# A change to a kernel

A Trainium2 kernel in raw Bass. Each change is traced through the code before it is run; then its result is given, and at the end why.

## The inputs

From the reference program:

~~~python
kernel_name = 'mk_recurrent_d4_jaxref_r8_984bf0'
~~~

The reference program's inputs, by name, type and shape:

~~~text
L0_attn_x: float32 [1, 2048, 128]
L0_attn_Wq: float32 [128, 128]
L0_attn_bq: float32 [128]
L0_attn_Wk: float32 [128, 128]
L0_attn_bk: float32 [128]
L0_attn_Wv: float32 [128, 128]
L0_attn_bv: float32 [128]
L0_attn_Wo: float32 [128, 128]
L0_attn_bo: float32 [128]
L0_ffn_weight: float32 [128, 128]
L0_ffn_aux_weight1: float32 [128, 128]
L0_ffn_aux_weight2: float32 [128, 128]
L0_ffn_bias: float32 [128]
L1_attn_Wq: float32 [128, 128]
L1_attn_bq: float32 [128]
L1_attn_Wk: float32 [128, 128]
L1_attn_bk: float32 [128]
L1_attn_Wv: float32 [128, 128]
L1_attn_bv: float32 [128]
L1_ffn_router_weight: float32 [32, 128]
L1_ffn_e_score_bias: float32 [32]
L1_ffn_gate_up_proj: float32 [32, 128, 128]
L1_ffn_down_proj: float32 [32, 128, 64]
L1_ffn_shared_gate_w: float32 [128, 128]
L1_ffn_shared_up_w: float32 [128, 128]
L1_ffn_shared_down_w: float32 [128, 128]
L2_attn_W_qkv: float32 [384, 128]
L2_attn_b_qkv: float32 [384]
L2_ffn_Wg: float32 [128, 24]
L2_ffn_W1: float32 [24, 128, 512]
L2_ffn_b1: float32 [24, 512]
L2_ffn_W2: float32 [24, 512, 128]
L2_ffn_b2: float32 [24, 128]
L2_ffn_ln_hid_w: float32 [4, 512]
L2_ffn_ln_hid_b: float32 [4, 512]
L2_ffn_ln_out_w: float32 [128]
L2_ffn_ln_out_b: float32 [128]
L3_attn_qw: float32 [128, 128]
L3_attn_kw: float32 [128, 128]
L3_attn_vw: float32 [128, 128]
L3_attn_ow: float32 [128, 128]
L3_ffn_Wr: float32 [128, 8]
L3_ffn_br: float32 [8]
L3_ffn_W1: float32 [8, 128, 512]
L3_ffn_b1: float32 [8, 512]
L3_ffn_W2: float32 [8, 512, 128]
L3_ffn_b2: float32 [8, 128]
~~~

## The kernel

This version passes the check below. Parts that the changes do not touch are left out, as marked.

~~~python
from contextlib import ExitStack
import concourse.bass as bass
import numpy as np
from concourse import mybir
F32, BF16, I32 = mybir.dt.float32, mybir.dt.bfloat16, mybir.dt.int32
ALU, ACT, AX = mybir.AluOpType, mybir.ActivationFunctionType, mybir.AxisListType
T = 2048
D = 128
P = 128
NT = T // P
BLK = 512
NB = T // BLK
TPB = BLK // P
HEADS = 16
HD = D // HEADS
PARTS = 3
STK = PARTS * PARTS * HD
VW = 32
# ... lines 19 to 28 left out
        self.engine, self.sem, self.n = engine, sem, 0
# ... lines 30 to 33 left out
class Stage:
# ... lines 35 to 43 left out
    def sb(self, name, shape, dt=F32):
        return self.ctx.enter_context(self.nc.sbuf_tensor(f"{self.tag}_{name}", list(shape), dt))
    def ps(self, name, shape, dt=F32):
        return self.ctx.enter_context(self.nc.psum_tensor(f"{self.tag}_{name}", list(shape), dt))
    def sem(self, name):
        sem = self.nc.alloc_semaphore(f"{self.tag}_{name}")
# ... lines 50 to 56 left out
    for _ in range(3):
# ... lines 58 to 84 left out
def norm(nc, K, layer, loads=()):
    with Stage(nc, f"norm{layer}") as S:
        stats, mv = K.stats, S.sb("mv", [P, NT, 2])
        var, rstd, tmp = S.sb("var", [P, NT]), S.sb("rstd", [P, NT]), S.sb("tmp", [P, NT])
        pT = S.ps("pT", [P, 2, BLK])
        order, normed, turned, kept = (S.sem(n) for n in ("order", "normed", "turned", "kept"))
        block = S.block()
        @block.sync
        def _(sp):
            for dst, src, sem in loads:
                sp.dma_start(dst, src).then_inc(sem, 16)
        @block.scalar
        def _(act):
            for c in range(NB):
                act.wait_ge(turned, c + 1)
                act.activation(K.xnT[:, c * BLK:(c + 1) * BLK], pT[:, c % 2, :], ACT.Copy).then_inc(kept, 1)
        @block.vector
        def _(dve):
            chain = Chain(dve, order)
            if layer == 0:
                for t in range(NT):
                    last = dve.bn_stats(stats[:, t, :], K.x[:, t, :])
                chain(last)
            for t in range(NT):
                last = dve.bn_aggr(mv[:, t, :], stats[:, t, :])
            chain(last)
            chain(dve.tensor_scalar(var[:, :], mv[:, :, 1], LN_EPS, None, ALU.add))
            rsqrt(dve, chain, rstd[:, :], var[:, :], tmp[:, :])
            for t in range(NT):
                dve.tensor_scalar(K.xn[:, t, :], K.x[:, t, :], mv[:, t, 0:1], rstd[:, t:t + 1],
                                  ALU.subtract, ALU.mult).then_inc(normed, 1)
        @block.tensor
        def _(pe):
            for t in range(NT):
                if t % TPB == 0 and t >= 2 * TPB:
                    pe.wait_ge(kept, t // TPB - 1)
                pe.wait_ge(normed, t + 1)
                mm = pe.transpose(pT[:, t // TPB % 2, t % TPB * P:(t % TPB + 1) * P], K.xn[:, t, :], K.ident[:, :])
                if t % TPB == TPB - 1:
                    mm.then_inc(turned, 1)
class Top1Routing:
    def __init__(self, nc, K, S, logits_bank, places_bank):
        E, SH = L3_E, [P, NT, L3_E]
        self.K = K
        self.raw, self.shifted, self.gates, self.hit, self.cand, self.chosen, self.base, self.count, self.through = (
            S.sb(n, SH) for n in ("raw", "shifted", "gates", "hit", "cand", "chosen", "base", "count", "through"))
        self.ones_of = S.sb("ones_of", SH, BF16)
        self.none, self.total, self.idx, self.slot = (S.sb(n, [P, NT]) for n in ("none", "total", "idx", "slot"))
        self.fills, self.tiles_of, self.end, self.start = (
            S.sb("fills", [P, E, NT]), S.sb("tiles_of", [P, E]), S.sb("end", [P, E]), S.sb("start", [P, E]))
        self.behind, self.expert = S.sb("behind", [P, L3_TILES, E]), S.sb("expert", [P, L3_TILES])
        self.routed, self.exp_ready, self.exped, self.order, self.picked, self.located, self.counted = (
            S.sem(f"route_{n}") for n in ("routed", "exp_ready", "exped", "order", "picked", "located", "counted"))
# ... lines 138 to 156 left out
    def dve_step(self, dve, i):
        K, E, SH = self.K, L3_E, [P, NT, L3_E]
# ... lines 159 to 186 left out
        if i == 3:
            dve.wait_ge(self.located, 1)
            chain(dve.tensor_copy(self.count[:, :, :], self.counts))
            for e in range(E):
                last = dve.tensor_tensor_scan(self.through[:, :, e], self.count[:, :, e], self.none[:, :], 0.0,
# ... lines 192 to 218 left out
def head_projections(nc, K, layer, wq, wk, wv, bq=None, bk=None, bv=None, rope=None, loads=()):
    with Stage(nc, f"proj{layer}") as S:
# ... lines 221 to 223 left out
        parts = [[S.sb(f"part{w}{a}", [P, T], BF16) for a in range(PARTS)] for w in range(2)]
# ... lines 225 to 230 left out
        (projected, vproj, taken, vkept, scaled_q, order, whole, hi, r1, mid, lo, stored) = (
            S.sem(n) for n in ("projected", "vproj", "taken", "vkept", "scaled_q", "order", "whole", "hi", "r1", "mid",
# ... lines 233 to 241 left out
        def _(sp):
            if rope:
                sp.wait_ge(K.rope_loaded, 32)
            for dst, src, sem in loads:
                sp.dma_start(dst, src).then_inc(sem, 16)
            for w in range(2):
                for a, done in enumerate((hi, mid, lo)):
                    sp.wait_ge(done, NB * (w + 1))
                    sp.dma_start(K.parts[w][:, a, :, :], parts[w][a][:, :]).then_inc(stored, 16)
            sp.wait_ge(stored, 16 * 2 * PARTS)
        @block.tensor
        def _(pe):
# ... lines 254 to 256 left out
            for n in range(N):
                w, b = divmod(n, NB)
                cols = slice(b * BLK, (b + 1) * BLK)
# ... lines 260 to 283 left out
        def _(act):
# ... lines 285 to 291 left out
            for n in range(N + 1):
                w, b = divmod(n, NB)
                cols = slice(b * BLK, (b + 1) * BLK)
                if n < N and not rope:
# ... lines 296 to 298 left out
                    act.activation(full[:, n % 4, :], pq[:, n % 4, :], ACT.Identity, bias=(bias[:, :], bk)[w],
                                   scale=scale if w == 0 else 1.0).then_inc(taken, 1)
                if n < N:
                    act.wait_ge(whole, n + 1)
                    act.activation(parts[w][0][:, cols], full[:, n % 4, :], ACT.Copy).then_inc(hi, 1)
# ... lines 304 to 310 left out
            if rope:
                for c in range(NB):
                    act.wait_ge(vproj, c + 1)
                    act.activation(*v_block(c), ACT.Copy).then_inc(vkept, 1)
        @block.vector
        def _(dve):
            chain = Chain(dve, order)
            dve.wait_ge(K.weights_loaded, WEIGHT_LOADS)
            if rope:
                dve.wait_ge(K.rope_loaded, 32)
            def turn(n):
                w, b = divmod(n, NB)
                cols = slice(b * BLK, (b + 1) * BLK)
                dve.wait_ge(projected, n + 1)
                chain(dve.tensor_tensor(swp[:, n % 2, :], ps_swap[:, n % 2, :], rope[3][:, cols], ALU.mult))
                if n >= 4:
                    dve.wait_ge(hi, n - 3)
                chain(dve.tensor_tensor(full[:, n % 4, :], pq[:, n % 4, :], rope[2][:, cols], ALU.mult))
                dve.tensor_tensor(full[:, n % 4, :], full[:, n % 4, :], swp[:, n % 2, :], ALU.add).then_inc(whole, 1)
            if rope:
                turn(0)
            for n in range(N + 1):
                if rope and n + 1 < N:
                    turn(n + 1)
                if n < N:
                    w, b = divmod(n, NB)
                    dve.wait_ge(hi, n + 1)
                    if n >= 4:
                        dve.wait_ge(lo, n - 3)
                    dve.tensor_tensor(rest[:, n % 4, :], full[:, n % 4, :], parts[w][0][:, b * BLK:(b + 1) * BLK],
                                      ALU.subtract).then_inc(r1, 1)
                if n >= 1:
                    w, b = divmod(n - 1, NB)
                    cols = slice(b * BLK, (b + 1) * BLK)
                    dve.wait_ge(mid, n)
                    dve.tensor_tensor(parts[w][2][:, cols], rest[:, (n - 1) % 4, :], parts[w][1][:, cols],
                                      ALU.subtract).then_inc(lo, 1)
                if rope:
                    for i, at in enumerate(ROUTE_AT):
                        if at == n:
                            routing.dve_step(dve, i)
            if not rope:
                for c in range(NB):
                    dve.wait_ge(vproj, c + 1)
                    dst, src = v_block(c)
                    dve.tensor_tensor(dst, src, bv.unsqueeze(1).broadcast_to([P, TPB, D]), ALU.add).then_inc(vkept, 1)
def causal_plan(causal):
# ... lines 358 to 405 stand in the diff
                               "used", "ot_kept", "zeroed"))
        v_preset = S.sem("v_preset")
        ones_set = [S.sem(f"ones_set{i}") for i in range(ROUND)]
# ... lines 409 to 415 stand in the diff
            with engine.Fori(start // ROUND, LOOPED // ROUND) as p:
                for c in range(ROUND):
                    one_head(p, c)
            for h in range(LOOPED, HEADS):
# ... lines 420 to 425 stand in the diff
                h = ROUND * p + c
                for r in range(PARTS):
                    rows = slice(r * PARTS * HD, (r + 1) * PARTS * HD)
                    sp.dma_start(qs[c % ROUND][rows, :], K.parts[0][h].rearrange("a d t -> (a d) t"))\
# ... lines 430 to 452 stand in the diff
        def _(pool):
            def take_v(p, c):
                h = ROUND * p + c
                if not isinstance(h, int) or h >= ROUND:
                    pool.wait_ge(ot_stored[c % ROUND], 16 * NB * (p + c // ROUND))
                pool.tensor_copy(vh[c % ROUND][:, :, 0:HD], K.v[:, :, bass.ds(h * HD, HD)]).then_inc(v_in, 1)
            def one_head(p, c):
                h = ROUND * p + c
                if exists(p, c + 1):
                    pool.wait_ge(used, NT * h + 2)
                    take_v(p, c + 1)
                pool.wait_ge(ot_kept, h + 2)
                for b in range(NB):
                    pool.dma_start(K.head_out[h, :, b * BLK:(b + 1) * BLK], ot[c][b * 32:b * 32 + HD + 1, :])\
                        .then_inc(ot_stored[c], 16)
            for i in range(1, ROUND):
                pool.memset(ks[i][64:96, :], 1.0).then_inc(ones_set[i], 1)
                pool.wait_ge(ones_set[i], 1)
            for i in range(ROUND):
                pool.memset(vh[i][:, :, HD:VW], 0.0).then_inc(zeroed, 1)
            pool.wait_ge(zeroed, ROUND)
            for i in range(ROUND):
                pool.memset(vh[i][:, :, HD:HD + 1], 1.0).then_inc(v_preset, 1)
            pool.wait_ge(v_preset, ROUND)
            take_v(0, 0)
            if scatter:
                scatter.start(pool)
            every_head(pool, one_head, start=ROUND)
            if scatter:
                scatter.finish(pool)
            for c in range(ROUND):
# ... lines 484 to 593 stand in the diff
                dve.wait_ge(splitting, 4 * g + 3)
                dve.tensor_copy(max_parts[:, 1, :], left[:, :]).then_inc(splitting, 1)
                dve.wait_ge(splitting, 4 * g + 4)
                dve.tensor_tensor(max_parts[:, 2, :], left[:, :], max_parts[:, 1, :], ALU.subtract).then_inc(split, 1)
            def one_head(p, c):
                h = ROUND * p + c
# ... lines 600 to 608 stand in the diff
            dve.memset(max_parts[:, PARTS:, :], 0.0)
# ... lines 610 to 619 stand in the diff
        sums, den = S.sb("sums", [P, T]), S.sb("den", [P, T])
        h1, h2 = S.sb("h1", [P, T]), S.sb("h2", [P, T])
        biased = S.sb("biased", [P, NB, TPB, D])
        pH, pR = S.ps("pH", [P, NB, BLK]), S.ps("pR", [P, NB, BLK])
        (loaded, inverted, scaled, ffn, ffn_kept, rows, b_kept, tanhed, gated, order) = (S.sem(n) for n in (
            "loaded", "inverted", "scaled", "ffn", "ffn_kept", "rows", "b_kept", "tanhed", "gated", "order"))
        block = S.block()
        tiles = [slice(c * TPB, (c + 1) * TPB) for c in range(NB)]
        @block.sync
        def _(sp):
            sp.dma_start(den[:, :], K.head_out[:, HD:HD + 1, :].broadcast_to([HEADS, HD, T])).then_inc(loaded, 16)
            sp.wait_ge(loaded, 16)
            sp.dma_start(sums[:, :], K.head_out[:, 0:HD, :]).then_inc(loaded, 16)
            sp.wait_ge(loaded, 32)
        @block.vector
        def _(dve):
            chain = Chain(dve, order)
            def row_of(name):
                return K.row[name][:, :].unsqueeze(1).broadcast_to([P, TPB, D])
            def rows_in(c):
                return pR[:, c, :].rearrange("p (t d) -> p t d", d=D)
            dve.wait_ge(loaded, 16)
            for c in range(NB):
                cols = slice(c * BLK, (c + 1) * BLK)
                dve.reciprocal(den[:, cols], den[:, cols]).then_inc(inverted, 1)
            for c in range(NB):
                dve.wait_ge(rows, c + 1)
                dve.tensor_tensor(biased[:, c], rows_in(c), row_of("L0_ffn_bias"), ALU.add).then_inc(b_kept, 1)
            for c in range(NB):
                cols = slice(c * BLK, (c + 1) * BLK)
                dve.wait_ge(inverted, c + 1)
                dve.wait_ge(loaded, 32)
                dve.tensor_tensor(sums[:, cols], sums[:, cols], den[:, cols], ALU.mult).then_inc(scaled, 1)
            for c in range(NB):
                dve.wait_ge(rows, NB + c + 1)
# ... lines 655 to 674 left out
        def _(pe):
            def to_rows(c, feature_major, w):
# ... lines 677 to 679 left out
                mm.then_inc(rows, 1)
# ... lines 681 to 696 left out
class Top6Routing:
    def __init__(self, nc, K, A, S):
        E = L1_E
        self.K, self.A = K, A
        self.shifted, self.gates, self.score, self.mask, self.hit = (
            S.sb(n, [P, NT, E]) for n in ("shifted", "gates", "score", "mask", "hit"))
        self.mx, self.total = S.sb("mx", [P, NT]), S.sb("total", [P, NT])
        self.top, self.place = S.sb("top", [P, NT, 8]), S.sb("place", [P, NT, 8])
        self.place_u = S.sb("place_u", [P, NT, 8], mybir.dt.uint32)
        self.parts = S.sb("parts", [P, NT, PARTS, E], BF16)
# ... lines 707 to 712 left out
    def make_selection(self, act):
        act.wait_ge(self.sel_in, 16)
        act.activation(self.K.sel[:, :], self.sel_f[:, :], ACT.Copy).then_inc(self.sel_made, 1)
# ... lines 716 to 720 left out
    def pe_turn(self, pe, banks):
        pe.wait_ge(self.split, 1)
# ... lines 723 to 727 left out
    def act_exp(self, act):
        act.wait_ge(self.exp_ready, 1)
        act.activation(self.gates[:, :, :], self.shifted[:, :, :], ACT.Exp).then_inc(self.exped, 1)
# ... lines 731 to 735 left out
    def dve_step(self, dve, i, bank):
        K, E = self.K, L1_E
        shape = [P, NT, E]
        gates, total, mask, hit, parts = self.gates[:, :, :], self.total[:, :], self.mask[:, :, :], self.hit[:, :, :], \
# ... lines 740 to 749 left out
        if i == 1:
            dve.wait_ge(self.exped, 1)
# ... lines 752 to 756 left out
        if i == 2:
            for t in range(NT):
                last = dve.max(self.top[:, t, :], self.score[:, t, :])
            chain(last)
        if i == 3:
            for t in range(NT):
                last = dve.max_index(self.place_u[:, t, :], self.top[:, t, :], self.score[:, t, :])
# ... lines 764 to 779 left out
        if i == 12:
# ... lines 781 to 783 left out
            dve.tensor_tensor(parts[:, :, 2, :], hit, parts[:, :, 1, :], ALU.subtract).then_inc(self.split, 1)
def attention_row_sums(nc, K, A, layer, wq, wk, wv, bq, bk, bv):
    scale = float(np.float32(1.0) / np.sqrt(np.float32(D)))
    with Stage(nc, f"rowsum{layer}") as S:
        qT, kT = S.sb("qT", [P, T]), S.sb("kT", [P, T])
        probs = S.sb("probs", [P, 2, T])
        row_max, neg, zero_neg = S.sb("row_max", [P, NT]), S.sb("neg", [P, NT]), S.sb("zero_neg", [P, NT])
        den, zero_p = K.row_den, K.row_zero
        pS = [S.ps(f"pS{n}", [P, T]) for n in range(2)]
        (projected, kept, vproj, vkept, scored, maxed, exped, order) = (
            S.sem(n) for n in ("projected", "kept", "vproj", "vkept", "scored", "maxed", "exped", "order"))
# ... lines 795 to 803 left out
        def _(pe):
# ... lines 805 to 817 left out
            for i in range(NT):
# ... lines 819 to 822 left out
                hi = (i + 1) * P
                for b in range(-(-hi // BLK)):
                    c0, c1 = b * BLK, min((b + 1) * BLK, hi)
                    diag = c1 == hi
# ... lines 827 to 835 left out
        def _(act):
# ... lines 837 to 841 left out
            for i in range(NT):
# ... lines 843 to 846 left out
                hi = (i + 1) * P
# ... lines 848 to 877 left out
class SingleHeadAttention:
    def __init__(self, nc, K, S, wq, wk, wv, bq, bk, bv):
        self.nc, self.K = nc, K
# ... lines 881 to 889 left out
        self.before = [sum(self.groups[:i]) for i in range(NT + 1)]
    def room(self, S):
        self.probs = [S.sb(f"probs{n}", [P, T]) for n in range(2)]
        self.probsT = S.sb("probsT", [P, 2, NT, P])
        self.pS, self.pT, self.pO = S.ps("pS", [P, NB, BLK]), S.ps("pT", [P, 2, BLK]), S.ps("pO", [P, BLK])
# ... lines 895 to 912 left out
    def pe_step(self, pe, i, lo, hi):
        K = self.K
        def scores(i):
            if i >= 1:
                pe.wait_ge(self.exped, i)
            end = (i + 1) * P
            for b in range(-(-end // BLK)):
                w = min(BLK, end - b * BLK)
                diag = b == i // TPB
# ... lines 922 to 926 left out
        def turn(i):
            pe.wait_ge(self.exped, i + 1)
            for c in range(self.groups[i]):
                n = self.before[i] + c
                if n >= 2:
                    pe.wait_ge(self.turn_kept, n - 1)
                for j in range(c * TPB, min(i + 1, (c + 1) * TPB)):
                    mm = pe.transpose(self.pT[:, n % 2, j % TPB * P:(j % TPB + 1) * P],
                                      self.probs[i % 2][:, j * P:(j + 1) * P], K.ident[:, :])
                mm.then_inc(self.turned, 1)
# ... lines 937 to 1096 left out
LOOP_EXPERTS = 4
# ... lines 1098 to 1100 left out
    lo, hi = tiles
# ... lines 1102 to 1109 left out
        weight, slot, held = S.sb("weight", [P, 2, NT]), S.sb("slot", [P, 2, NT]), S.sb("held", [P, 2, NT])
        place = S.sb("place", [P, 2, NT])
        attention.room(S)
        consts_in, routed, exp_ready, exped, order, picked, located, placed, combined, scattered = (
            S.sem(n) for n in ("consts_in", "routed", "exp_ready", "exped", "order", "picked", "located", "placed",
                               "combined", "scattered"))
# ... lines 1116 to 1212 left out
def expert_pass(nc, K, tag, src, weights, bias, width_in, width_out, dst, resident=None):
    F = width_in // P
    R = L2_HALF
    with Stage(nc, tag) as S:
        rows = [S.sb(f"rows{j}", [R, 2, width_in]) for j in range(LOOP_EXPERTS)]
# ... lines 1218 to 1223 left out
        rows_in, w_in, bias_in, stored = ([S.sem(f"{n}{j}") for j in range(LOOP_EXPERTS)]
                                          for n in ("rows_in", "w_in", "bias_in", "stored"))
# ... lines 1226 to 1261 left out
            def turn(l, first, k):
                n = LOOP_HALVES * l + k
                if k % 2 == 0:
                    pe.wait_ge(rows_in[k // 2], 16 * (l + 1))
                if not first or k >= 2:
                    pe.wait_ge(turn_kept, n - 1)
                for f in range(F):
                    mm = pe.transpose(pT[:, k % 2, f * R:(f + 1) * R], rows[k // 2][:, k % 2, f * P:(f + 1) * P],
                                      K.ident[0:R, 0:R])
                mm.then_inc(turned, 1)
# ... lines 1272 to 1316 left out
def combine_top2(nc, K, A, last, attention, tiles):
    W = D if last else L2_H
    G = 1 if last else L2_GROUPS
    src = K.y_slots if last else K.h_slots
    RING = 2 * TPB
    with Stage(nc, f"combine{int(last)}") as S:
# ... lines 1323 to 1329 left out
        loaded, weighed, taken, order, normed, rectified, gated = (S.sem(n) for n in (
# ... lines 1331 to 1333 left out
        lo, hi = tiles
        steps = list(range(lo, hi + 1))
        places = [steps[len(steps) * k // (2 * NB):len(steps) * (k + 1) // (2 * NB)] for k in range(2 * NB)]
# ... lines 1337 to 1373 left out
        def _(dve):
# ... lines 1375 to 1385 left out
            for c in range(NB):
# ... lines 1387 to 1398 left out
                for t in group:
                    dve.wait_ge(taken, t + 1)
                    end = dve.bn_stats(stats[:, t, :], mixed[:, t % RING, :])
# ... lines 1402 to 1404 left out
                for t in group:
                    end = dve.bn_aggr(mv[:, t, :], stats[:, t, :])
# ... lines 1407 to 1411 left out
                for t in group:
                    m = mixed[:, t % RING, :]
                    end = dve.scalar_tensor_tensor(m, m, mv[:, t, 0:1], ln_w[:, g, :], ALU.subtract, ALU.mult)
# ... lines 1415 to 1448 left out
def layer2(nc, K, A):
    with Stage(nc, "single") as S:
        attention = SingleHeadAttention(nc, K, S, K.w["L2_Wq"], K.w["L2_Wk"], K.w["L2_Wv"], K.col["L2_bq"],
                                        K.col["L2_bk"], K.row["L2_bv"])
        with Stage(nc, "first") as first:
            w1, w1_in = first.sb("w1", [D, L2_E, 1, L2_H]), first.sem("w1_in")
            loads = [(w1[:, e:e + LOOP_EXPERTS], A["L2_W1"][:, e:e + LOOP_EXPERTS], w1_in)
# ... lines 1456 to 1465 left out
class Top1Scatter:
    def __init__(self, nc, K):
        self.K, self.scattered = K, nc.alloc_semaphore("scattered3")
# ... lines 1469 to 1476 left out
def experts_top1(nc, K, out):
    LAST = L3_TILES - 1
    with Stage(nc, "experts3") as S:
        rows, rowsT = [S.sb(f"rows{n}", [P, D]) for n in range(2)], S.sb("rowsT", [P, 2, P])
# ... lines 1481 to 1490 left out
        rows_in, stored = ([S.sem(f"{n}{k}") for k in range(2)] for n in ("rows_in", "stored"))
# ... lines 1492 to 1496 left out
        pS = [pT[:, 0, :], pT[:, 1, :], pH[:, 0, :], pH[:, 1, :]]
# ... lines 1498 to 1512 left out
        def _(sp):
            def load(i, n):
# ... lines 1515 to 1539 left out
        def _(pe):
            def turn(i, n):
                if reused(i):
                    pe.wait_ge(turn_kept, 2 * i + n - 1)
                pe.wait_ge(rows_in[n], 16 * (i + 1))
                pe.transpose(pT[:, n, 0:P], rows[n][:, :], K.ident[:, :]).then_inc(turned, 1)
            def open_tile(i, n):
# ... lines 1547 to 1550 left out
                pe.matmul(pH[:, n, :], rowsT[:, n, :], K.w1_3[:, e, :], start=True, stop=True).then_inc(opened, 1)
# ... lines 1552 to 1575 left out
            pe.wait_ge(K.l3_loaded, L3_LOADS)
# ... lines 1577 to 1589 left out
        def _(act):
            def keep_turned(i, n):
# ... lines 1592 to 1594 left out
                act.activation(rowsT[:, n, :], pT[:, n, 0:P], ACT.Copy).then_inc(turn_kept, 1)
# ... lines 1596 to 1613 left out
        def _(dve):
            def add_bias(i, n):
# ... lines 1616 to 1619 left out
                dve.tensor_tensor(inner[:, n, :], pH[:, n, :], K.b1_3[:, e, :], ALU.add).then_inc(biased, 1)
            def body(i, n):
# ... lines 1622 to 1627 left out
                dve.tensor_tensor(outs[:, n, :], pY[:, n, 0:D], K.b2_3[:, e, :], ALU.add).then_inc(kept, 1)
            dve.wait_ge(K.l3_loaded, L3_LOADS)
# ... lines 1630 to 1633 left out
            for b in range(NB):
                cols = slice(b * BLK, (b + 1) * BLK)
                dve.reciprocal(den[:, cols], den[:, cols]).then_inc(inverted, 1)
                dve.wait_ge(inverted, b + 1)
                dve.tensor_tensor(sums[:, cols], sums[:, cols], den[:, cols], ALU.mult).then_inc(scaled, 1)
# ... lines 1639 to 1655 left out
def recurrent_layers(nc, A, out):
    with ExitStack() as ctx:
        def sb(name, shape, dt=F32):
            return ctx.enter_context(nc.sbuf_tensor(f"k_{name}", list(shape), dt))
        def dram(name, shape, dt=F32):
            return nc.dram_tensor(f"k_{name}_dram", tuple(shape), dt, kind="Internal").ap()
        K = Kept()
        K.x, K.xn, K.s, K.g, K.v = (sb(n, [P, NT, D]) for n in ("x", "xn", "s", "g", "v"))
        K.xnT = sb("xnT", [D, T])
        K.ident = sb("ident", [P, P])
        K.ident_b, K.above_b, K.ones_b, K.neg_above, K.neg_below = (
            sb(n, [P, P], BF16) for n in ("ident_b", "above_b", "ones_b", "neg_above", "neg_below"))
        K.squares = sb("squares", [D, len(SQUARES), D])
        K.w = {n: K.squares[:, i, :] for i, n in enumerate(SQUARES)}
        K.narrow = sb("narrow", [P, sum(NARROW.values())])
        K.col, at = {}, 0
        for n, width in NARROW.items():
            K.col[n] = K.narrow[:, at:at + width]
            at += width
        K.iota, K.floor, K.after = K.col["c_iota"], K.col["c_floor"], K.col["c_after"]
        K.wr1, K.wg2, K.wr3 = K.col["wr1"], K.col["wg2"], K.col["wr3"]
        K.sgate1, K.sup1, K.sdown1 = K.w["sgate1"], K.w["sup1"], K.w["sdown1"]
        K.rows_of = sb("rows_of", [P, sum(ROWS.values())])
        K.row, at = {}, 0
        for n, width in ROWS.items():
            K.row[n] = K.rows_of[:, at:at + width]
            at += width
        K.stats = sb("stats", [P, NT, 6])
        K.coef = sb("coef", [P, 2, NT])
        K.slot_i, K.place_i = sb("slot_i", [P, 2, NT], I32), sb("place_i", [P, 2, NT], I32)
        K.parts = [dram(f"parts{w}", (HEADS, PARTS, HD, T), BF16) for w in range(2)]
        K.head_out = dram("head_out", (HEADS, HD + 1, T))
        slots_x, slots_hid = (dram(n, ((L2_SLOTS + 2 * T) * w,)) for n, w in (("x_slots", D), ("hid_slots", L2_H)))
        K.x_slots, K.hid_slots = (a.rearrange("(n d) -> n d", d=w) for a, w in ((slots_x, D), (slots_hid, L2_H)))
        K.h_slots, K.y_slots = dram("h_slots", (L2_SLOTS, L2_H)), dram("y_slots", (L2_SLOTS, D))
        slots_x3 = dram("x3_slots", (L3_TILES * P * D,))
        K.x3_slots, K.y3_slots = slots_x3.rearrange("(n d) -> n d", d=D), dram("y3_slots", (L3_TILES * P, D))
        K.to_clear = [a[0:n * w].rearrange("(p c) -> p c", p=P) for a, n, w in (
            (slots_x, L2_SLOTS, D), (slots_hid, L2_SLOTS, L2_H), (slots_x3, L3_TILES * P, D))]
        K.slot3_i, K.gate = sb("slot3_i", [P, NT], I32), sb("gate", [P, NT])
        K.tile_expert = sb("tile_expert", [P, L3_TILES], I32)
        K.weights_loaded, K.l1_loaded, K.rope_loaded, K.l3_loaded, K.cleared = (
            nc.alloc_semaphore(n) for n in ("weights_loaded", "l1_loaded", "rope_loaded", "l3_loaded", "cleared"))
        K.clears = 16 * sum(-(-a.shape[1] // CLEAR) for a in K.to_clear)
        with ExitStack() as layer1:
            def sb1(name, shape, dt=F32):
                return layer1.enter_context(nc.sbuf_tensor(f"k_{name}", list(shape), dt))
            K.zeros = sb1("zeros", [P, CLEAR])
            K.combT, K.sel = sb1("combT", [PARTS * L1_E, T], BF16), sb1("sel", [PARTS * L1_E, L1_J * P], BF16)
# ... lines 1705 to 1709 left out
            norm(nc, K, 0)
            head_projections(nc, K, 0, K.w["L0_attn_Wq"], K.w["L0_attn_Wk"], K.w["L0_attn_Wv"], K.col["L0_attn_bq"],
                             K.col["L0_attn_bk"], K.row["L0_attn_bv"])
            attention_heads(nc, K, 0, causal=False)
            finish_layer0(nc, K)
            loads = [(dst[:], A[n], K.l1_loaded) for dst, n in ((K.gate1, "gate1"), (K.up1, "up1"), (K.down1, "down1"))]
            loads += [(a[:, c:min(c + CLEAR, a.shape[1])], K.zeros[:, 0:min(CLEAR, a.shape[1] - c)], K.cleared)
                      for a in K.to_clear for c in range(0, a.shape[1], CLEAR)]
            norm(nc, K, 1, loads)
            attention_row_sums(nc, K, A, 1, K.w["L1_attn_Wq"], K.w["L1_attn_Wk"], K.w["L1_attn_Wv"], K.col["L1_attn_bq"],
                               K.col["L1_attn_bk"], K.row["L1_attn_bv"])
# ... lines 1721 to 1735 stand in the diff
    i, tok = np.arange(P), np.arange(NT)[None, :] * P + np.arange(P)[:, None]
    masks = np.stack([i[None, :] > i[:, None], i[None, :] < i[:, None], np.ones((P, P), bool)], axis=1)
    c = {"c_ident": np.eye(P), "c_masks": masks, "c_iota": np.broadcast_to(np.arange(L1_E), (P, L1_E)),
         "c_floor": np.where(tok == T - 1, LOWEST, 0.0), "c_after": T - 1 - tok}
    sel1 = np.zeros((PARTS, L1_E, L1_E, L1_I))
    sel1[:, np.arange(L1_E), np.arange(L1_E)] = 1
    c["c_sel1"] = sel1.reshape(PARTS * L1_E, L1_E * L1_I)
    group = np.arange(NT) // (NT // L2_GROUPS)
    c["c_base2"] = np.broadcast_to(2 * L2_HALF * np.arange(L2_E) + L2_CAP * group[:, None], (P, NT, L2_E))
    c["c_spare2"] = L2_SLOTS + T * np.arange(2)[None, :, None] + tok[:, None, :]
    f32 = np.float32
    freq = np.arange(T, dtype=f32)[None, :] * (f32(1) / f32(10000) ** (np.arange(0, HD, 2, dtype=f32) / f32(HD)))[:, None]
    sign = np.where(np.arange(HD) % 2 == 0, -1, 1)[:, None]
    c["c_cos"] = np.tile(np.repeat(np.cos(freq), 2, axis=0), (HEADS, 1))
    c["c_sin"] = np.tile(np.repeat(np.sin(freq), 2, axis=0) * sign, (HEADS, 1))
    c = {n: np.ascontiguousarray(a, dtype=np.float32) for n, a in c.items()}
    return c
def layouts(I):
    A = {n: a for n, a in I.items() if n[:3] in ("L0_", "L1_", "L3_") or n.startswith("L2_ffn")}
    A["x"] = A.pop("L0_attn_x").reshape(T, D)
    gate_up = A.pop("L1_ffn_gate_up_proj")
    A["gate1"] = gate_up[:, :L1_I].reshape(L1_E * L1_I, D).T
    A["up1"] = gate_up[:, L1_I:].reshape(L1_E * L1_I, D).T
    A["down1"] = A.pop("L1_ffn_down_proj").transpose(0, 2, 1).reshape(L1_J, P, D).transpose(1, 0, 2)
    for n, m in (("sgate1", "shared_gate_w"), ("sup1", "shared_up_w"), ("sdown1", "shared_down_w"),
                 ("wr1", "router_weight")):
        A[n] = A.pop("L1_ffn_" + m).T
    for n, m in enumerate("qkv"):
        A["L2_W" + m] = I["L2_attn_W_qkv"][n * D:(n + 1) * D].T
# ... lines 1765 to 1778 left out
def kernel(**inputs):
# ... lines 1780 to 1782 left out
    arrays, A = {}, {}
    laid_out = layouts({n: np.asarray(a) for n, a in inputs.items()})
    for name, a in laid_out.items():
        a = np.ascontiguousarray(a)
        arrays[f"in_{name}_dram"] = a
        A[name] = nc.dram_tensor(f"in_{name}_dram", a.shape, mybir.dt.from_np(a.dtype), kind="ExternalInput").ap()
# ... lines 1789 to 1792 left out
~~~

## The check

Each version is built for the chip and then run in the instruction-level simulator with its race detector on. The run must end, and the outputs must be finite and agree with the reference within bounds. A version can fail by a data race, a semaphore race, a deadlock, NaN or inf, wrong values, a read of memory that it has not written, or a refusal by the build. The simulator fills memory that was never written with NaN and refuses most reads of bytes that still belong to an earlier tile.

## Change 1, to the kernel above

~~~diff
--- before.py
+++ after.py
@@ -358,48 +358,48 @@
     units, runs = [], []
     for u in range(NT):
         lo = u * P if causal else 0
-        halves = []
-        for a in range(2):
-            cols = [(b, max(b * BLK, lo), (b + 1) * BLK) for b in (2 * a, 2 * a + 1) if (b + 1) * BLK > lo]
-            if cols:
-                halves.append((a, cols))
-        units.append(halves)
+        units.append([(b, max(b * BLK, lo), (b + 1) * BLK) for b in range(NB) if (b + 1) * BLK > lo])
     for i in range(NT):
         hi = (i + 1) * P if causal else T
-        runs += [(i, b, min(BLK, hi - b * BLK), causal and hi <= (b + 1) * BLK) for b in range(NB) if b * BLK < hi]
+        blocks = [(b, min(BLK, hi - b * BLK)) for b in range(NB) if b * BLK < hi]
+        for k in range(0, len(blocks), 2):
+            runs.append((i, blocks[k:k + 2], causal and k + 2 >= len(blocks)))
     return units, runs
 def attention_heads(nc, K, layer, causal, scatter=None):
     units, runs = causal_plan(causal)
-    NR = len(runs)
-    chunks = [(u, a, cols) for u, halves in enumerate(units) for a, cols in halves]
+    ITEMS = len(runs)
+    chunks = [(u, cols) for u, blocks in enumerate(units) for cols in blocks]
     NC = len(chunks)
     first_chunk = [min(n for n, c in enumerate(chunks) if c[0] == u) for u in range(NT)] + [NC]
     ROUND = 3
     LOOPED = (HEADS - 2) // ROUND * ROUND
-    TURN_AT = 12 if causal else 3
-    ITEMS = NR + 1
-    LEAD = TURN_AT + ITEMS // (3 if causal else 4)
+    SLACK = 2
+    LEAD = SLACK + ITEMS // (3 if causal else 4)
     EVEN = 550
-    FILLED = 3
-    load = [EVEN + sum(c1 - c0 for _, cols in units[u] for _, c0, c1 in cols) for u in range(NT)]
+    FILLED, RING = 2, 3
+    HALF = 64
+    load = [EVEN + sum(c1 - c0 for _, c0, c1 in blocks) for blocks in units]
     upto = [round(ITEMS * sum(load[:u]) / sum(load)) for u in range(NT + 1)]
-    items = list(range(TURN_AT)) + [None] + list(range(TURN_AT, NR))
-    first_items = [None] + list(range(NR))
+    TURN_UNIT = min(u for u in range(NT) if upto[u] + LEAD >= ITEMS + SLACK)
+    TURN_AT = first_chunk[TURN_UNIT + 1]
+    EVENTS = NC + 1
     def ahead(u):
         return [(1, j) if j < ITEMS else (2, j - ITEMS) for j in range(upto[u] + LEAD, upto[u + 1] + LEAD)]
     with Stage(nc, f"heads{layer}") as S:
         qs = [S.sb(f"qs{i}", [P, T], BF16) for i in range(ROUND)]
         ks = [S.sb(f"ks{i}", [P, T], BF16) for i in range(ROUND)]
+        qd = [S.sb(f"qd{i}", [P, T], BF16) for i in range(ROUND)]
+        kd = [S.sb(f"kd{i}", [P, T], BF16) for i in range(ROUND)]
         vh = [S.sb(f"vh{i}", [P, NT, VW]) for i in range(ROUND)]
         ot = [S.sb(f"ot{i}", [P, BLK]) for i in range(ROUND)]
         probs = [S.sb(f"probs{i}", [P, T]) for i in range(2)]
-        run_max = S.sb("run_max", [P, NT, NB])
+        run_max = S.sb("run_max", [P, NT, NB // 2])
         neg_max = S.sb("neg_max", [P, NT])
         left, warm = S.sb("left", [P, NT]), S.sb("warm", [P, 1])
         max_parts = S.sb("max_parts", [P, P // NT, NT], BF16)
         max_rows = S.sb("max_rows", [PARTS * NT, P], BF16)
-        pS = S.ps("pS", [P, 2, 2 * BLK])
-        pM = S.ps("pM", [P, FILLED, BLK])
+        pS = S.ps("pS", [P, RING, BLK])
+        pM = S.ps("pM", [P, FILLED, 2 * BLK])
         pO = S.ps("pO", [P, BLK])
         preset, scored, exped, filled, taken, splitting, split, rows_in, v_in, used, ot_kept, zeroed = (
             S.sem(n) for n in ("preset", "scored", "exped", "filled", "taken", "splitting", "split", "rows_in", "v_in",
@@ -409,7 +409,7 @@
         stacked = [S.sem(f"stacked{i}") for i in range(ROUND)]
         ot_stored = [S.sem(f"ot_stored{i}") for i in range(ROUND)]
         block = S.block()
-        LOADS = 6
+        LOADS = 12
         def every_head(engine, one_head, start=0):
             for h in range(start):
                 one_head(h // ROUND, h % ROUND)
@@ -420,6 +420,8 @@
                 one_head(h // ROUND, h % ROUND)
         def exists(p, c):
             return not isinstance(p, int) or ROUND * p + c < HEADS
+        def place(p, c, n):
+            return n + (1 if n >= TURN_AT and exists(p, c + 1) else 0)
         @block.sync
         def _(sp):
             def load_stacks(p, c):
@@ -430,23 +432,29 @@
                       .then_inc(stacked[c % ROUND], 16)
                     sp.dma_start(ks[c % ROUND][rows, :], K.parts[1][h, r].unsqueeze(0).broadcast_to([PARTS, HD, T]))\
                       .then_inc(stacked[c % ROUND], 16)
-            def load_max_rows(p, c):
-                g = ROUND * p + c
-                last = not exists(p, c + 1)
-                sp.wait_ge(taken, ITEMS * (g + 1) + (0 if last else TURN_AT))
+                for r in range(PARTS):
+                    n = PARTS if r < PARTS - 1 else PARTS - 1
+                    rows = slice(HALF + r * PARTS * HD, HALF + (r * PARTS + n) * HD)
+                    sp.dma_start(qd[c % ROUND][rows, :], K.parts[0][h, 0:n].rearrange("a d t -> (a d) t"))\
+                      .then_inc(stacked[c % ROUND], 16)
+                    sp.dma_start(kd[c % ROUND][rows, :], K.parts[1][h, r].unsqueeze(0).broadcast_to([n, HD, T]))\
+                      .then_inc(stacked[c % ROUND], 16)
+            def load_max_rows(c):
                 for a in range(PARTS):
                     sp.dma_start(qs[c % ROUND][STK + a:STK + a + 1, :].rearrange("o (t c) -> o t c", c=P),
                                  max_rows[a * NT:(a + 1) * NT, :]).then_inc(rows_in, 16)
             def one_head(p, c):
                 if exists(p, c + 2):
-                    sp.wait_ge(scored, NC * (ROUND * p + c) + 1)
+                    sp.wait_ge(scored, EVENTS * (ROUND * p + c) + 2)
                     load_stacks(p, c + 2)
                 if exists(p, c + 1):
-                    load_max_rows(p, c + 1)
+                    sp.wait_ge(exped, EVENTS * (ROUND * p + c) + TURN_AT + 2)
+                    load_max_rows(c + 1)
             for c in range(2):
                 sp.wait_ge(ones_set[c], 1)
                 load_stacks(0, c)
-            load_max_rows(0, 0)
+            sp.wait_ge(exped, 1)
+            load_max_rows(0)
             sp.wait_ge(ones_set[2], 1)
             every_head(sp, one_head)
         @block.gpsimd
@@ -484,110 +492,121 @@
                 pool.wait_ge(ot_stored[c], 16 * NB * len(range(c, HEADS, ROUND)))
         @block.tensor
         def _(pe):
-            def fill(p, c, j, run):
-                g, n = ROUND * p + c, ITEMS * (ROUND * p + c) + j - 1
-                slot = (ITEMS * c + j - 1) % FILLED
+            def fill(p, c, j):
+                n, slot = ITEMS * (ROUND * p + c) + j, j % FILLED
+                i, blocks, masked = runs[j]
+                if j == 0:
+                    pe.wait_ge(stacked[c % ROUND], 16 * LOADS * (p + c // ROUND + 1))
                 if not isinstance(n, int) or n >= FILLED:
                     pe.wait_ge(taken, n - FILLED + 1)
-                if run is None:
-                    pe.wait_ge(split, g)
-                    pe.transpose(pM[:, slot, :].bitcast(BF16)[:, 0:P],
-                                 max_parts[:, :, :].rearrange("p a t -> p (a t)"), K.ident_b[:, :]).then_inc(filled, 1)
-                else:
-                    i, b, w, masked = runs[run]
-                    if run == 0:
-                        pe.wait_ge(stacked[c % ROUND], 16 * LOADS * (p + c // ROUND + 1))
-                    mm = pe.matmul(pM[:, slot, 0:w], qs[c % ROUND][0:STK, i * P:(i + 1) * P],
-                                   ks[c % ROUND][0:STK, b * BLK:b * BLK + w], start=True, stop=not masked)
-                    if masked:
-                        mm = pe.matmul(pM[:, slot, w - P:w], K.ident_b[:, :], K.neg_above[:, :], start=False, stop=True)
+                for k, (b, w) in enumerate(blocks):
+                    rows = slice(k * HALF, (k + 1) * HALF)
+                    last = k == len(blocks) - 1
+                    mm = pe.matmul(pM[:, slot, k * BLK:k * BLK + w], (qs, qd)[k][c % ROUND][rows, i * P:(i + 1) * P],
+                                   (ks, kd)[k][c % ROUND][rows, b * BLK:b * BLK + w], start=True,
+                                   stop=not (masked and last))
+                if not masked:
                     mm.then_inc(filled, 1)
+            def mask(j):
+                _, blocks, masked = runs[j]
+                if masked:
+                    end = (len(blocks) - 1) * BLK + blocks[-1][1]
+                    pe.matmul(pM[:, j % FILLED, end - P:end], K.ident_b[:, :], K.neg_above[:, :], start=False,
+                              stop=True).then_inc(filled, 1)
+            def fill_all(p, todo):
+                for k in range(0, len(todo), FILLED):
+                    for c, j in todo[k:k + FILLED]:
+                        fill(p, c, j)
+                    for c, j in todo[k:k + FILLED]:
+                        mask(j)
+            def turn(p, c, event):
+                e, slot = event
+                if not isinstance(e, int) or e >= RING:
+                    pe.wait_ge(exped, e - RING + 1)
+                pe.wait_ge(split, ROUND * p + c + 1)
+                pe.transpose(pS[:, slot, :].bitcast(BF16)[:, 0:P], max_parts[:, :, :].rearrange("p a t -> p (a t)"),
+                             K.ident_b[:, :]).then_inc(scored, 1)
             def score_chunk(p, c, n):
                 h = ROUND * p + c
-                u, _, cols = chunks[n]
+                u, (b, c0, c1) = chunks[n]
+                e = EVENTS * h + place(p, c, n) + 1
+                slot = (EVENTS * c + place(p, c, n) + 1) % RING
                 if n == 0:
                     pe.wait_ge(rows_in, 16 * PARTS * (h + 1))
-                if not isinstance(h, int) or h > 0 or n >= 2:
-                    pe.wait_ge(exped, NC * h + n - 1)
-                for b, c0, c1 in cols:
-                    o = c0 % (2 * BLK)
-                    diag = causal and c0 == u * P
-                    mm = pe.matmul(pS[:, (NC * c + n) % 2, o:o + c1 - c0],
-                                   ks[c % ROUND][0:STK + PARTS, u * P:(u + 1) * P],
-                                   qs[c % ROUND][0:STK + PARTS, c0:c1], start=True, stop=not diag)
-                    if diag:
-                        mm = pe.matmul(pS[:, (NC * c + n) % 2, o:o + P], K.ident_b[:, :], K.neg_below[:, :],
-                                       start=False, stop=True)
+                if not isinstance(e, int) or e >= RING:
+                    pe.wait_ge(exped, e - RING + 1)
+                diag = causal and c0 == u * P
+                mm = pe.matmul(pS[:, slot, 0:c1 - c0], ks[c % ROUND][0:STK + PARTS, u * P:(u + 1) * P],
+                               qs[c % ROUND][0:STK + PARTS, c0:c1], start=True, stop=not diag)
+                if diag:
+                    mm = pe.matmul(pS[:, slot, 0:P], K.ident_b[:, :], K.neg_below[:, :], start=False, stop=True)
                 mm.then_inc(scored, 1)
             def sum_unit(p, c, u):
                 h = ROUND * p + c
                 if u == 0:
                     pe.wait_ge(v_in, h + 1)
                     pe.wait_ge(ot_kept, h + 1)
-                pe.wait_ge(exped, NC * h + first_chunk[u + 1])
-                for _, cols in units[u]:
-                    for b, c0, c1 in cols:
-                        mm = pe.matmul(pO[b * 32:b * 32 + VW, c0 - b * BLK:c1 - b * BLK], vh[c][:, u, :],
-                                       probs[u % 2][:, c0:c1], start=(u == 0),
-                                       stop=(u == (4 * b + 3 if causal else NT - 1)))
+                pe.wait_ge(exped, EVENTS * h + place(p, c, first_chunk[u + 1] - 1) + 2)
+                for b, c0, c1 in units[u]:
+                    mm = pe.matmul(pO[b * 32:b * 32 + VW, c0 - b * BLK:c1 - b * BLK], vh[c][:, u, :],
+                                   probs[u % 2][:, c0:c1], start=(u == 0),
+                                   stop=(u == (4 * b + 3 if causal else NT - 1)))
                 mm.then_inc(used, 1)
             def one_head(p, c):
                 for u in range(NT):
-                    todo = [(c + d, j, items[j]) for d, j in ahead(u) if exists(p, c + d)]
-                    if not exists(p, c + 2):
-                        todo += [(c + d, 0, None) for d, j in ahead(u)
-                                 if not exists(p, c + d) and exists(p, c + d - 1) and j == TURN_AT]
+                    fill_all(p, [(c + d, j) for d, j in ahead(u) if exists(p, c + d)])
+                    if u == TURN_UNIT and exists(p, c + 1):
+                        turn(p, c + 1, (EVENTS * (ROUND * p + c) + TURN_AT + 1, (EVENTS * c + TURN_AT + 1) % RING))
                     if u < NT - 1:
-                        scores = [(c, n) for n in range(first_chunk[u + 1], first_chunk[u + 2])]
-                    else:
-                        scores = [(c + 1, n) for n in range(first_chunk[1])] if exists(p, c + 1) else []
-                    places = len(scores) + 2
-                    for k in range(places):
-                        for item in todo[len(todo) * k // places:len(todo) * (k + 1) // places]:
-                            fill(p, *item)
-                        if k < len(scores):
-                            score_chunk(p, *scores[k])
-                        elif k == len(scores):
-                            sum_unit(p, c, u)
+                        for n in range(first_chunk[u + 1], first_chunk[u + 2]):
+                            score_chunk(p, c, n)
+                    elif exists(p, c + 1):
+                        for n in range(first_chunk[1]):
+                            score_chunk(p, c + 1, n)
+                    sum_unit(p, c, u)
             pe.wait_ge(preset, 1)
-            for j in range(1, ITEMS):
-                fill(0, 0, j, first_items[j])
-            for j, run in enumerate(items[:LEAD]):
-                fill(0, 1, j, run)
+            fill_all(0, [(0, j) for j in range(ITEMS)] + [(1, j) for j in range(SLACK)])
+            turn(0, 0, (0, 0))
+            fill_all(0, [(1, j) for j in range(SLACK, LEAD)])
             for n in range(first_chunk[1]):
                 score_chunk(0, 0, n)
             every_head(pe, one_head)
         @block.scalar
         def _(act):
+            def keep_rows(event):
+                e, slot = event
+                act.wait_ge(scored, e + 1)
+                act.activation(max_rows[:, :], pS[:, slot, :].bitcast(BF16)[0:PARTS * NT, 0:P], ACT.Copy)\
+                   .then_inc(exped, 1)
             def one_head(p, c):
                 h = ROUND * p + c
-                for n, (u, _, cols) in enumerate(chunks):
-                    act.wait_ge(scored, NC * h + n + 1)
-                    act.wait_ge(used, NT * h + u + 1)
-                    c0, c1 = cols[0][1], cols[-1][2]
-                    o = c0 % (2 * BLK)
-                    act.activation(probs[u % 2][:, c0:c1], pS[:, (NC * c + n) % 2, o:o + c1 - c0], ACT.Exp)\
-                       .then_inc(exped, 1)
+                for n, (u, (b, c0, c1)) in enumerate(chunks):
+                    if n == TURN_AT and exists(p, c + 1):
+                        keep_rows((EVENTS * h + TURN_AT + 1, (EVENTS * c + TURN_AT + 1) % RING))
+                    slot = (EVENTS * c + place(p, c, n) + 1) % RING
+                    act.wait_ge(scored, EVENTS * h + place(p, c, n) + 2)
+                    if n == first_chunk[u]:
+                        act.wait_ge(used, NT * h + u + 1)
+                    act.activation(probs[u % 2][:, c0:c1], pS[:, slot, 0:c1 - c0], ACT.Exp).then_inc(exped, 1)
             act.activation(warm[:, :], K.x[:, 0, 0:1], ACT.Exp)
+            keep_rows((0, 0))
             every_head(act, one_head)
         @block.vector
         def _(dve):
-            def take(p, c, j, run):
-                g, n = ROUND * p + c, ITEMS * (ROUND * p + c) + j - 1
-                slot = (ITEMS * c + j - 1) % FILLED
+            def take(p, c, j):
+                g, n = ROUND * p + c, ITEMS * (ROUND * p + c) + j
+                i, blocks, _ = runs[j]
                 dve.wait_ge(filled, n + 1)
-                if run is not None:
-                    i, b, w, _ = runs[run]
-                    dve.reduce_max(run_max[:, i, b:b + 1], pM[:, slot, 0:w], AX.X).then_inc(taken, 1)
-                else:
-                    if not isinstance(g, int) or g > 1:
-                        dve.wait_ge(rows_in, 16 * PARTS * (g - 1))
-                    dve.tensor_copy(max_rows[:, :], pM[:, slot, :].bitcast(BF16)[0:PARTS * NT, 0:P]).then_inc(taken, 1)
-                if j < ITEMS - 1 or not exists(p, c):
+                width = sum(w for _, w in blocks)
+                k = blocks[0][0] // 2
+                dve.reduce_max(run_max[:, i, k:k + 1], pM[:, j % FILLED, 0:width], AX.X).then_inc(taken, 1)
+                if j < ITEMS - 1:
                     return
-                dve.wait_ge(taken, ITEMS * (g + 1) - 1)
+                dve.wait_ge(taken, ITEMS * (g + 1))
                 dve.tensor_reduce(neg_max[:, :], run_max[:, :, :], AX.X, ALU.max, negate=True).then_inc(splitting, 1)
                 dve.wait_ge(splitting, 4 * g + 1)
+                if not isinstance(g, int) or g > 0:
+                    dve.wait_ge(rows_in, 16 * PARTS * g)
                 dve.tensor_copy(max_parts[:, 0, :], neg_max[:, :]).then_inc(splitting, 1)
                 dve.wait_ge(splitting, 4 * g + 2)
                 dve.tensor_tensor(left[:, :], neg_max[:, :], max_parts[:, 0, :], ALU.subtract).then_inc(splitting, 1)
@@ -600,9 +619,7 @@
                 for u in range(NT):
                     for d, j in ahead(u):
                         if exists(p, c + d):
-                            take(p, c + d, j, items[j])
-                        elif exists(p, c + d - 1) and j == TURN_AT:
-                            take(p, c + d, 0, None)
+                            take(p, c + d, j)
                 dve.wait_ge(used, NT * (h + 1) + 2)
                 dve.tensor_copy(ot[c][:, :], pO[:, :]).then_inc(ot_kept, 1)
             dve.memset(ks[0][64:96, :], 1.0).then_inc(ones_set[0], 1)
@@ -610,10 +627,10 @@
             dve.memset(run_max[:, :, :], LOWEST).then_inc(preset, 1)
             dve.engine_nop().then_inc(used, 2)
             dve.engine_nop().then_inc(ot_kept, 1)
-            for j in range(1, ITEMS):
-                take(0, 0, j, first_items[j])
-            for j, run in enumerate(items[:LEAD]):
-                take(0, 1, j, run)
+            for j in range(ITEMS):
+                take(0, 0, j)
+            for j in range(LEAD):
+                take(0, 1, j)
             every_head(dve, one_head)
 def finish_layer0(nc, K):
     with Stage(nc, "finish0") as S:
@@ -1721,15 +1738,17 @@
             ffn_top6(nc, K)
         norm(nc, K, 2)
         layer2(nc, K, A)
-        K.cos, K.sin = sb("cos", [D, T]), sb("sin", [D, T])
         K.w1_3, K.w2_3 = sb("w1_3", [D, L3_E, L3_H]), sb("w2_3", [P, L3_E, L3_F, D])
         K.b1_3, K.b2_3 = sb("b1_3", [P, L3_E, L3_H]), sb("b2_3", [P, L3_E, D])
-        norm(nc, K, 3, [(K.cos[:], A["c_cos"], K.rope_loaded), (K.sin[:], A["c_sin"], K.rope_loaded)])
-        head_projections(nc, K, 3, K.w["L3_attn_qw"], K.w["L3_attn_kw"], K.w["L3_attn_vw"],
-                         rope=(K.w["L3_qw_swapped"], K.w["L3_kw_swapped"], K.cos, K.sin),
-                         loads=[(dst[:], src, K.l3_loaded) for dst, src in (
-                             (K.w1_3, A["w1_3"]), (K.w2_3, A["w2_3"]), (K.b1_3, A["L3_ffn_b1"].partition_broadcast(P)),
-                             (K.b2_3, A["L3_ffn_b2"].partition_broadcast(P)))])
+        with ExitStack() as rotary:
+            K.cos, K.sin = (rotary.enter_context(nc.sbuf_tensor(f"k_{n}", [D, T], F32)) for n in ("cos", "sin"))
+            norm(nc, K, 3, [(K.cos[:], A["c_cos"], K.rope_loaded), (K.sin[:], A["c_sin"], K.rope_loaded)])
+            head_projections(nc, K, 3, K.w["L3_attn_qw"], K.w["L3_attn_kw"], K.w["L3_attn_vw"],
+                             rope=(K.w["L3_qw_swapped"], K.w["L3_kw_swapped"], K.cos, K.sin),
+                             loads=[(dst[:], src, K.l3_loaded) for dst, src in (
+                                 (K.w1_3, A["w1_3"]), (K.w2_3, A["w2_3"]),
+                                 (K.b1_3, A["L3_ffn_b1"].partition_broadcast(P)),
+                                 (K.b2_3, A["L3_ffn_b2"].partition_broadcast(P)))])
         attention_heads(nc, K, 3, causal=True, scatter=Top1Scatter(nc, K))
         experts_top1(nc, K, out)
 def constants():
~~~

### Trace

1. The diff in order.
 - `causal_plan`: a unit becomes a list of single blocks; a run holds up to two blocks.
 - `attention_heads` constants: `ITEMS`, `SLACK`, `LEAD`, `TURN_UNIT`, `TURN_AT`, `EVENTS`, `RING = 3`, `FILLED = 2`.
 - New SBUF `qd`, `kd`; `run_max` narrowed; `pS` is three slots of one bank, `pM` two slots of two banks.
 - `LOADS` 12, new `place`, new stack loads; `load_max_rows` waits on `exped`.
 - PE: `fill`, `mask`, `fill_all`, `turn`, `score_chunk`, `sum_unit`.
 - ACT: `keep_rows` copies max rows. DVE: `take` loses that copy, and its wait on `rows_in` moves ahead of the write of `max_parts`.
 - End: `cos`/`sin` move into an inner `ExitStack`.

2. Counts. Non-causal: 16 × 2 = 32 runs, `NC` = 64, `EVENTS` = 65, `LEAD` = 10, `upto[u]` = 2u, so `TURN_UNIT` needs 2u + 10 >= 34, u = 12, `TURN_AT` = 52. Causal: i = 0..7 gives one run, 8..15 two, so `ITEMS` = 24; `NC` = 16+12+8+4 = 40, `EVENTS` = 41, `LEAD` = 10. Loads are 2598 − 128u, total 26208; `upto[7]` = 14, `upto[8]` = 16, so `TURN_UNIT` = 8 and `TURN_AT` = 16+12+2 = 30. Both lie before unit 15, so ACT's `n == TURN_AT` does occur.

3. PSUM. `pS` 3 banks, `pM` 4, `pO` 1: eight. Each fill matmul writes `k * BLK` onward, at most 512 columns, one bank. `ITEMS` is even in both layers, so `j % FILLED` equals n % 2 across heads. 65 % 3 = 2 and 41 % 3 = 2; a three-head trip adds a multiple of three, so `(EVENTS * c + ...) % RING` matches the global event modulo 3.

4. Do the half stacks hold the right products? HD = 8, `STK` = 72. Stack row r·24 + a·8 pairs q part a with k part r. Rows 0..63 leave out only (2,2), the low-by-low product. `qd`/`kd` get rows 64..87, 88..111, 112..127 with n = 3, 3, 2: the same 64 rows. Every row of 64..127 is written before `stacked` reaches 16·12 per head. The final scores still use rows 0..74 of `qs`/`ks`; the maximum only shifts the exponent and is used consistently in numerator and denominator. No value fault there.

5. Could the concurrent row tiles collide? Rows 0..63 always go to a slot's first bank and rows 64..127 to its second. The Trainium skill (PSUM) warns about different row tiles of one tiling mode in one bank; here the halves never share one. The mask uses the full array after its bank's opening matmul, a different mode. The Trainium skill (TensorE) states that matmuls complete in program order, so `filled` on the last matmul covers the earlier half. `mask` writes `end-P:end`; for i = 5, blocks (0,512),(1,256), end = 768, columns 640..767, inside what k = 1 opened.

6. Can `fill_all` block on its own batch? Item n waits `taken >= n - 1`, hence item n − 2, in an earlier batch whose masks are already issued. At the start, 34 items go in: (1,0) is n = 32 and waits 31, (1,1) is n = 33 and waits 32. DVE's first split waits on `taken` = 32 alone, since g = 0 skips `rows_in`. Then `turn(0,0,(0,0))` waits `split >= 1`. No cycle.

7. Events by hand. Event 0 is head 0's turn; chunk n of head h is 65h + place + 1. At head 0: chunk 51 is event 52, the turn event 53, chunk 52 event 54, chunk 63 event 65; head 1 begins at 66. Head 15 has no turn and `place` adds nothing. PE issues `turn` just before unit 13's scores, chunk 52; ACT calls `keep_rows` at n = 52. Orders agree. Reuse: event e waits `exped >= e - 2`, which includes event e − 3. `sum_unit` waits for place + 2, the count after that chunk's Exp.

8. Does the four-chunk unit with three slots hang? Unit u+1's fourth chunk waits for ACT's first, and ACT waits `used >= NT*h + u + 2`, which with the preset 2 means unit u − 1 is summed; that sum was issued earlier on PE. At a head's end, the next head's first chunks need `rows_in`, released by the unit-12 (or 8) turn. DVE's closing `used` wait needs the last sum, issued right after those chunks. This suspicion ends in progress.

9. Who orders `max_parts` and `max_rows`? DVE writes parts for g after `rows_in >= 48g`; that count follows the DMA, which follows `keep_rows`, which follows the transpose of g − 1. ACT overwrites `max_rows` in head h after a scored chunk of head h, and PE's chunk 0 waited `rows_in >= 48(h+1)`. For h = 0 the opening `load_max_rows(0)` supplies 48. SP's `exped` threshold 65h + 54 is the count after event 65h + 53.

10. Slot reuse of `qs`, `ks`, `qd`, `kd`: head h+2 loads after `scored >= 65h + 2`, the first chunk of head h, so head h − 1's fills and scores are complete. PE's fills of h+2 start with the position 32 item, after SP can issue that load: its two waits belong to head h − 1's turn and head h's first chunk. The same `stacked` semaphore has one batch outstanding.

11. `take`: `reduce_max` reads 0:width, contiguous as the first block is always 512 wide when a second follows; column k is 0 or 1 of `run_max[P, 16, 2]`, the unused one holding `LOWEST`. ACT reads bf16 from PSUM partitions 0..47, a legal read; transpose output is bf16 as its input.

12. Space. `qd`, `kd` add 6 × 4096 = 24576 bytes; layer 3 gives back 16384 from `cos`/`sin`. The total cannot be formed, as layer-1 and expert sizes lie in omitted lines. `cos`/`sin` are last read in `head_projections`; `rope_loaded` is waited there, and the `l3_loaded` destinations stay allocated. Whether an omitted line names `K.cos` later is not shown.

13. Weighing: the riskiest new access is ACT's write of `max_rows` under SP's DMA, closed by `pe.wait_ge(rows_in, 16 * PARTS * (h + 1))` ahead of the scored chunk. Counters, slots and waits agree at first, middle and last head. Remaining doubt is SBUF space in layer 0 and the mixed row tiling. The forecast is a pass.

Verdict before the run: it passes the check (chance of passing: 81 in 100).

### Result

The version failed with a data race.

~~~text
PsumBankConflict: PSUM bank conflict (core 0): DVE READ(heads3_pM) and the earlier PE WRITE(heads3_pM) both use PSUM bank 5, partitions 0-31, and nothing orders them: the earlier instruction is PE instruction #4772 and engine DVE is only synchronized with PE instructions through #4771.
Prior Instruction I-11887 :  PE Matmult out=[dt.float32@heads3_pM_set+1408:[[2048, 128], [1, 128]]] in=[dt.bfloat16@k_neg_above_set:[[128, 128], [1, 128]], dt.bfloat16@k_ident_b_set:[[128, 128], [1, 128]]] start_tensor_calc=False stop_tensor_calc=True tile_size=(128, 128) tile_position=(0, 0)  update:S[heads3_filled]++1
Current Instruction I-14956 : DVE TensorReduce wait:S[heads3_filled]>=R[DVE_tmp_14953] out=[dt.float32@heads3_run_max_set+23:[[32, 128], [1, 1]]] in=[dt.float32@heads3_pM_set+1024:[[2048, 128], [1, 512]]] op=AluOpType.max axis=AxisListType.X  update:S[heads3_taken]++1
~~~

## Trying a fix

DVE's `reduce_max` reads slot 1 of `heads3_pM` while PE's mask matmul at +1408, #4772, is unordered; DVE is synchronized only through #4771. Column 23 of `run_max` means i = 11, k = 1: run j = 15, masked. In layer 3 `upto` begins 0, 2, 5, 7, so with `LEAD` = 10 unit 2 hands `fill_all` runs 15 and 16 as one batch. Run 16 is unmasked: `fill` increments `filled` on its last matmul, before `mask(15)` increments. For head 1, n = 39, DVE waits for 40 and run 16 supplies it. The deferred mask loop added by the change set this off; pairs 17/18, 19/20 and 21/22 repeat it. Increments must follow item order. Flushing pending masks inside `fill_all` before an unmasked run covers every such pair, whatever its offset.

~~~diff
--- before.py
+++ after.py
@@ -515,9 +515,14 @@
                               stop=True).then_inc(filled, 1)
             def fill_all(p, todo):
-                for k in range(0, len(todo), FILLED):
-                    for c, j in todo[k:k + FILLED]:
-                        fill(p, c, j)
-                    for c, j in todo[k:k + FILLED]:
-                        mask(j)
+                late = []
+                for c, j in todo:
+                    if len(late) == FILLED or not runs[j][2]:
+                        for m in late:
+                            mask(m)
+                        late = []
+                    fill(p, c, j)
+                    late.append(j)
+                for m in late:
+                    mask(m)
             def turn(p, c, event):
                 e, slot = event
~~~

Every `filled` increment now follows item order, so count n + 1 includes item n's mask. Before `fill` of item n at most item n − 1 is pending, so its wait for item n − 2 cannot block on an unissued mask. Totals and memory stay unchanged. Masks may follow a half-array fill more closely, as already occurs for single run 23. Later layer-3 stages may still hide a fault, but a pass is likely. Chance of passing: 83 in 100.

The patched version passed the check.

The run confirms the cause and the patch: in each batch `filled` now rises in item order, a cure, though the patched version was not run on a chip. Where an unmasked run follows a masked one, the pending mask is issued before that fill, so the two fills of such a batch lose their adjacency on PE; a fill followed by a masked run keeps it. No other printed place needs the same mend.

## Why change 1 failed

`take` waits by count with `dve.wait_ge(filled, n + 1)`, so `filled` must rise in item order. Before the change, `fill` put a masked run's single increment on its mask matmul and issued it before the next run's matmuls, which kept count and item together.

A chip could be harmed too: the Trainium skill (PSUM) says that a TensorE write and a VectorE read in one bank and quadrant at the same time raise `PSUM_COLLISION`, with mostly wrong data read.

The trace in hindsight. Step 6 stopped short. It asked only whether `fill_all` could block, and checked prologue batches, which start at even items. It never asked in which order one batch increments `filled`. Step 5 read "so `filled` on the last matmul covers the earlier half"; that is true of a run's own increment, but a count does not tell which run's increment made it up.

Step 2 had already printed the loads, so `upto[2]` = round(5068/1092) = 5 was within reach, and with it a batch that starts at an odd item. Setting `if not masked:` with its `mm.then_inc(filled, 1)` beside the second loop calling `mask(j)` shows the swap.

Step 6's first turn numbers (34 items in, `taken` = 32, n = 32 and 33) and step 10's "position 32 item" hold only for the non-causal layer; the causal one has 24 items a head. The counts of 65 events a head in steps 7, 9 and 10 are likewise right only for the non-causal layer; the causal one has 41. Step 13's "Counters, slots and waits agree" is false for `filled`. The run of the patched version showed no second fault.

To carry over. When a change batches work so that some items signal late and others at once, list the increments of each batch in issue order, for every batch start the schedule produces, and check that a consumer counting items cannot be released by a later item's increment before the counted item's own work is done.
